# A change to a kernel

A Trainium2 kernel in Tile. Each change is traced through the code before it is run; then its result is given, and at the end why.

## The inputs

The reference program's inputs, by name, type and shape:

~~~text
L0_attn_x: float32 [2, 2048, 256]
L0_attn_Wq: float32 [256, 256]
L0_attn_bq: float32 [256]
L0_attn_Wk: float32 [256, 256]
L0_attn_bk: float32 [256]
L0_attn_Wv: float32 [256, 256]
L0_attn_bv: float32 [256]
L0_attn_Wo: float32 [256, 256]
L0_attn_bo: float32 [256]
L0_ffn_w_gate: float32 [704, 256]
L0_ffn_w_up: float32 [704, 256]
L0_ffn_w_down: float32 [256, 704]
~~~

## The kernel

This version passes the check below.

~~~python
from contextlib import ExitStack
import concourse.bass as bass
import concourse.tile as tile
from concourse import mybir
from concourse._compat import with_exitstack
from concourse.masks import make_identity
F32 = mybir.dt.float32
F32R = mybir.dt.float32r
BF16 = mybir.dt.bfloat16
I32 = mybir.dt.int32
AF = mybir.ActivationFunctionType
ALU = mybir.AluOpType
AX = mybir.AxisListType
PSUM = bass.MemoryType.PSUM
P = 128
N_HEAD = 16
HD = 16
SLOT = 32
STRIP = 64
GROUP = 4
NG = N_HEAD // GROUP
NDUO = N_HEAD // 2
AUG = HD + 1
ROPE_BASE = 2500
LN_EPS = 1e-5
NEG = -1.0e30
CH = 512
TPC = CH // P
BLOCK = 16
ORDERED = (
    mybir.EngineType.PE,
    mybir.EngineType.DVE,
    mybir.EngineType.Activation,
    mybir.EngineType.Pool,
)
MAGIC = 1.5 * 2.0**22
EXPONENT = 0x7F800000
NUDGE = 1.0 - 1.5 * 2.0**-23
def merged(*lists):
    lists = [x for x in lists if x]
    done = [0] * len(lists)
    out = []
    while any(d < len(x) for d, x in zip(done, lists)):
        i = min(
            (i for i in range(len(lists)) if done[i] < len(lists[i])),
            key=lambda i: (done[i] + 0.5) / len(lists[i]),
        )
        out.append(lists[i][done[i]])
        done[i] += 1
    return out
@with_exitstack
def layer_kernel(
    ctx: ExitStack,
    tc: tile.TileContext,
    x: bass.AP,
    wq: bass.AP,
    bq: bass.AP,
    wk: bass.AP,
    bk: bass.AP,
    wv: bass.AP,
    bv: bass.AP,
    wo: bass.AP,
    bo: bass.AP,
    w_gate: bass.AP,
    w_up: bass.AP,
    w_down: bass.AP,
    rope: bass.AP,
    out: bass.AP,
):
    nc = tc.nc
    B, T, E = x.shape
    I = w_gate.shape[0]
    NT = T // P
    NC = T // CH
    KE = E // P
    KI = -(-I // P)
    IH = I // 2
    NBLK = E // P
    DUOS = NDUO // NBLK
    HEADS = N_HEAD // NBLK
    const = ctx.enter_context(tc.tile_pool(name="const", bufs=1))
    qry = ctx.enter_context(tc.tile_pool(name="qry", bufs=5))
    spill = ctx.enter_context(
        tc.tile_pool(name="spill", bufs=4, space=bass.MemoryType.DRAM)
    )
    att = ctx.enter_context(tc.tile_pool(name="att", bufs=2))
    exps = ctx.enter_context(tc.tile_pool(name="exps", bufs=4))
    pre = ctx.enter_context(tc.tile_pool(name="pre", bufs=1))
    ffn = ctx.enter_context(tc.tile_pool(name="ffn", bufs=2))
    ps_s = ctx.enter_context(tc.tile_pool(name="ps_s", bufs=3, space=PSUM))
    ps_a = ctx.enter_context(tc.tile_pool(name="ps_a", bufs=1, space=PSUM))
    ps_m = ctx.enter_context(tc.tile_pool(name="ps_m", bufs=1, space=PSUM))
    ident = const.tile([P, P], F32, name="ident")
    make_identity(nc, ident)
    def triangle(name, sign):
        full = pre.tile([P, 2, P], F32, tag="t1", name="tri")
        nc.gpsimd.memset(full, 0.0)
        for strip in range(2):
            part = full[strip * STRIP : (strip + 1) * STRIP]
            nc.gpsimd.affine_select(
                out=part,
                in_=part,
                compare_op=ALU.is_ge,
                fill=NEG,
                base=0,
                pattern=[[-sign * STRIP, 2], [sign, P]],
                channel_multiplier=-sign,
            )
        t = const.tile([P, 2, P], BF16, name=name)
        nc.vector.tensor_copy(t, full)
        return t
    mask_q = triangle("mask_q", 1)
    mask_k = triangle("mask_k", -1)
    pick = const.tile([P, STRIP], BF16, name="pick")
    for strip in range(2):
        rows = slice(strip * STRIP, (strip + 1) * STRIP)
        nc.vector.tensor_copy(pick[rows], ident[rows, rows])
    less = []
    for d in range(2):
        flat = pre.tile([P, P], F32, tag="cs", name="flat")
        nc.gpsimd.memset(flat, 0.0)
        for h in range(2):
            r = STRIP * h + SLOT * d
            nc.gpsimd.memset(flat[r : r + SLOT], -1.0)
        t = const.tile([P, P], F32R, name=f"less{d}")
        nc.vector.tensor_copy(t, flat)
        less.append(t)
    minus_half = const.tile([P, 1], F32, name="minus_half")
    nc.gpsimd.memset(minus_half, -0.5)
    mslots = const.tile([P, TPC, GROUP, SLOT], F32, name="mslots")
    nc.gpsimd.memset(mslots, 0.0)
    bqk = const.tile([P, 2, 2, NBLK], F32, name="bqk")
    brows = pre.tile([4 * NBLK, P], F32, tag="xn", name="brows", bufs=3)
    for i, vec in enumerate((bq, bk)):
        plain = vec.rearrange("(n o) -> n o", n=NBLK)
        nc.scalar.dma_start(brows[i * NBLK : (i + 1) * NBLK], plain)
        rows = brows[(2 + i) * NBLK : (3 + i) * NBLK]
        for s in range(2):
            nc.scalar.dma_start(
                rows.rearrange("n (h s e) -> n h s e", s=2, e=HD // 2)[:, :, s],
                plain.rearrange("n (h s e) -> n h s e", s=2, e=HD // 2)[:, :, 1 - s],
            )
    bvb = const.tile([P, E], F32, name="bvb")
    bob = const.tile([P, E], F32, name="bob")
    nc.scalar.dma_start(bvb, bv.partition_broadcast(P))
    nc.scalar.dma_start(bob, bo.partition_broadcast(P))
    kTs, vs = {}, {}
    for c in range(NC):
        for blk in range(NBLK):
            kTs[c, blk] = const.tile([P, DUOS, CH], F32R, name=f"kT{c}_{blk}")
            v = const.tile([P, TPC * HEADS * AUG + HD], F32, name=f"v{c}_{blk}")
            vs[c, blk] = v
    wqkT = const.tile([P, KE, 2, 2, E], F32, name="wqkT")
    wvT = const.tile([P, KE, E], F32, name="wvT")
    woT = const.tile([P, KE, E], F32, name="woT")
    wgT = const.tile([P, KE, I], F32, name="wgT")
    wuT = const.tile([P, KE, I], F32, name="wuT")
    wdT = const.tile([P, KI, E], F32, name="wdT")
    def small(cols, name):
        return ps_m.tile([P, CH], F32, tag="pm", name=name)[:, :cols]
    last = {}
    seen = 0
    def in_order():
        nonlocal seen
        made = nc.cur_bb.bb.instructions
        new = []
        for ins in reversed(made):
            if len(new) == len(made) - seen:
                break
            new.append(ins)
        for ins in reversed(new):
            if ins.engine not in ORDERED:
                continue
            if ins.engine in last:
                tc.add_manual_dep(
                    ins,
                    last[ins.engine],
                    mybir.DependencyInfo(
                        mybir.DependencyClass.NoSync, mybir.DependencyReason.DATA
                    ),
                    reason="order of tracing",
                )
            last[ins.engine] = ins.name
        seen = len(made)
    def deviation(pool, src):
        stats = pool.tile([P, 6], F32, tag="stats", name="stats")
        mv = pool.tile([P, 2], F32, tag="mv", name="mv")
        ve = pool.tile([P, 1], F32, tag="ve", name="ve")
        rstd = pool.tile([P, 1], F32, tag="rstd", name="rstd")
        nc.vector.bn_stats(stats, src)
        nc.vector.bn_aggr(mv, stats)
        nc.gpsimd.tensor_scalar(ve, mv[:, 1:2], LN_EPS, 1.0, ALU.add, ALU.mult)
        nc.gpsimd.tensor_tensor(rstd, ve, minus_half, ALU.pow)
        return mv, rstd
    def normed(dst, src, mv, rstd):
        nc.vector.tensor_scalar(dst, src, mv[:, 0:1], rstd, ALU.subtract, ALU.mult)
    def fp4(src, engine=nc.gpsimd):
        r, n = src.shape
        nb = n // BLOCK
        def blocks(t):
            return t.rearrange("p (n k) -> p n k", k=BLOCK)
        def spread(t):
            return t.unsqueeze(2).to_broadcast([r, nb, BLOCK])
        scale = ffn.tile([P, nb], F32, tag=f"scale{n}", name="scale")[:r]
        def scaled():
            inv = ffn.tile([P, nb], F32, tag=f"inv{n}", name="inv")[:r]
            nc.vector.tensor_reduce(
                scale, blocks(src), AX.X, ALU.max, apply_absolute_value=True
            )
            nc.vector.tensor_scalar(scale, scale, 1.0 / 6.0, 1e-12, ALU.mult, ALU.max)
            nc.vector.reciprocal(inv, scale)
            nc.gpsimd.tensor_scalar(inv, inv, NUDGE, 1.0, ALU.mult, ALU.mult)
            engine.tensor_tensor(blocks(src), blocks(src), spread(inv), ALU.mult)
        def rounded():
            step = ffn.tile([P, n], F32, tag="step", name="step", bufs=1)[:r]
            nc.vector.tensor_scalar(
                step.bitcast(I32), src.bitcast(I32), EXPONENT, None, ALU.bitwise_and
            )
            nc.vector.tensor_scalar(step, step, 1.0, MAGIC, ALU.max, ALU.mult)
            engine.tensor_tensor(src, src, step, ALU.add)
            engine.tensor_tensor(src, src, step, ALU.subtract)
            engine.tensor_tensor(blocks(src), blocks(src), spread(scale), ALU.mult)
        return scaled, rounded
    def load_plain(w, tag):
        raw = pre.tile([P, KE, E], F32, tag=tag, name="wraw")
        nc.sync.dma_start(raw, w.rearrange("(r p) i -> p r i", p=P))
        return raw
    def transpose_plain(raw, put):
        pt = small(KE * E, "ptw").rearrange("p (k r o) -> p k r o", k=KE, r=KE)
        for k in range(KE):
            for r in range(KE):
                nc.tensor.transpose(pt[:, k, r, :], raw[:, r, k * P : (k + 1) * P], ident)
        put(pt.rearrange("p k r o -> p k (r o)"))
    def put_exchanged(i):
        def put(pt):
            nc.scalar.copy(wqkT[:, :, i, 0, :], pt)
            for k in range(KE):
                dst = wqkT[:, k, i, 1, :].rearrange("p (h s e) -> p h s e", s=2, e=HD // 2)
                src = pt[:, k].rearrange("p (h s e) -> p h s e", s=2, e=HD // 2)
                for s in range(2):
                    nc.scalar.copy(dst[:, :, s], src[:, :, 1 - s])
        return put
    def load_rounded(w, row, rows, col, cols, put):
        st = {}
        def load():
            raw = ffn.tile([P, E], F32, tag="xn", name="wr")[:rows, :cols]
            nc.sync.dma_start(raw, w[row : row + rows, col : col + cols])
            st["raw"] = raw
            st["scaled"], st["rounded"] = fp4(raw)
        def turn():
            pt = small(KE * P, "ptr").rearrange("p (k o) -> p k o", k=KE)
            for k in range(0, cols, P):
                n = min(P, cols - k)
                nc.tensor.transpose(
                    pt[:n, k // P, :rows], st["raw"][:, k : k + n], ident[:rows, :rows]
                )
            put(pt)
        return [
            (0, load),
            (3, lambda: st["scaled"]()),
            (2, lambda: st["rounded"]()),
            (4, turn),
        ]
    def weight_items():
        items = []
        for w, wT in ((w_gate, wgT), (w_up, wuT)):
            for row in range(0, I, P):
                rows = min(P, I - row)
                def put(pt, wT=wT, row=row, rows=rows):
                    nc.scalar.copy(wT[:, :, row : row + rows], pt[:, :, :rows])
                items.append(load_rounded(w, row, rows, 0, E, put))
        for row in range(0, E, P):
            for col in range(0, I, E):
                cols = min(E, I - col)
                def put(pt, row=row, col=col, cols=cols):
                    for k in range(0, cols, P):
                        n = min(P, cols - k)
                        nc.scalar.copy(
                            wdT[:n, (col + k) // P, row : row + P], pt[:n, k // P, :]
                        )
                items.append(load_rounded(w_down, row, P, col, cols, put))
        return items
    xnTs, qTs = {}, {}
    def norm_steps(b, c):
        st = {}
        def load(i):
            t = c * TPC + i
            if i == 0:
                xnTs[b, c] = pre.tile([P, KE, CH], F32, tag="xnT", name="xnT")
            st[i] = pre.tile([P, E], F32, tag="xn", name="xin", bufs=3)
            nc.sync.dma_start(st[i], x[b, t * P : (t + 1) * P, :])
        def spread(i):
            st[i] = st[i], *deviation(pre, st[i])
        def norm(i):
            st[i], *by = st[i]
            normed(st[i], st[i], *by)
        def turn(i):
            pt = small(KE * P, "ptx").rearrange("p (k o) -> p k o", k=KE)
            for k in range(KE):
                nc.tensor.transpose(pt[:, k, :], st[i][:, k * P : (k + 1) * P], ident)
            nc.scalar.copy(xnTs[b, c][:, :, i * P : (i + 1) * P], pt)
        steps = []
        for i in range(TPC + 3):
            for what, lag in ((turn, 3), (norm, 2), (spread, 1), (load, 0)):
                if 0 <= i - lag < TPC:
                    steps.append((1, lambda what=what, at=i - lag: what(at)))
        return steps
    def project_steps(b, c, blk):
        cols = slice(blk * P, (blk + 1) * P)
        st = {}
        def begin():
            st["cs"] = pre.tile([P, 2, CH], F32, tag="cs", name="cs")
            nc.sync.dma_start(
                st["cs"].rearrange("p s q -> p (s q)"),
                rope[:, c * 2 * CH : (c + 1) * 2 * CH],
            )
        def product(i):
            xnT = xnTs[b, c]
            pj = ps_s.tile([P, 2, CH], F32, tag="ps", name="pj")
            t1 = pre.tile([P, CH], F32, tag="t1", name="t1")
            t2 = pre.tile([P, CH], F32R, tag="t2", name="t2")
            for half in range(2):
                for k in range(KE):
                    nc.tensor.matmul(
                        pj[:, half, :],
                        lhsT=wqkT[:, k, i, half, cols],
                        rhs=xnT[:, k, :],
                        start=(k == 0),
                        stop=(k == KE - 1),
                    )
                nc.vector.scalar_tensor_tensor(
                    (t1, t2.bitcast(F32))[half],
                    pj[:, half, :],
                    bqk[:, half, i, blk : blk + 1],
                    st["cs"][:, half, :],
                    ALU.add,
                    ALU.mult,
                )
            nc.gpsimd.tensor_tensor(t1, t1, t2.bitcast(F32), ALU.add)
            st["turned"] = t1, t2
        def laid_out(i):
            t1, t2 = st["turned"]
            high = pre.tile([P, CH], F32R, tag="high", name="high")
            nc.scalar.copy(high, t1)
            nc.gpsimd.tensor_tensor(t2, t1, high.bitcast(F32), ALU.subtract)
            parts = spill.tile([DUOS, 2, 2, HD, CH], F32, tag="parts", name="parts")
            for part, src in enumerate((high, t2)):
                nc.sync.dma_start(
                    parts[:, :, part].rearrange("d h e q -> (d h) e q"), src.bitcast(F32)
                )
            per = DUOS // 2
            if i == 0:
                for half in range(2):
                    qTs[b, c, 2 * blk + half] = qry.tile(
                        [P, per, CH], F32R, tag="qT", name="qT"
                    )
            for h in range(2):
                for half in range(2):
                    at = STRIP * h + SLOT * half
                    if i == 0:
                        for pair in range(2):
                            nc.sync.dma_start(
                                qTs[b, c, 2 * blk + pair][at : at + SLOT].bitcast(F32),
                                parts[per * pair : per * (pair + 1), h].rearrange(
                                    "d s e q -> (s e) d q"
                                ),
                            )
                    else:
                        src = parts[:, h, half].rearrange("d e q -> e d q")
                        for twice in range(2):
                            to = at + HD * twice
                            nc.sync.dma_start(
                                kTs[c, blk][to : to + HD].bitcast(F32), src
                            )
        def values():
            if b == 0:
                nc.gpsimd.memset(vs[c, blk], 1.0)
            pv = small(CH, "pv").rearrange("p (i o) -> p i o", i=TPC)
            for i in range(TPC):
                for k in range(KE):
                    nc.tensor.matmul(
                        pv[:, i, :],
                        lhsT=xnTs[b, c][:, k, i * P : (i + 1) * P],
                        rhs=wvT[:, k, cols],
                        start=(k == 0),
                        stop=(k == KE - 1),
                    )
            nc.vector.tensor_tensor(
                vs[c, blk][:, : TPC * HEADS * AUG].rearrange(
                    "p (i h e) -> p i h e", i=TPC, e=AUG
                )[:, :, :, 1:],
                pv.rearrange("p i (h e) -> p i h e", e=HD),
                bvb[:, cols]
                .rearrange("p (h e) -> p h e", e=HD)
                .unsqueeze(1)
                .to_broadcast([P, TPC, HEADS, HD]),
                ALU.add,
            )
        return [
            (0, begin),
            (4, lambda: product(0)),
            (5, lambda: laid_out(0)),
            (4, lambda: product(1)),
            (5, lambda: laid_out(1)),
            (1, values),
        ]
    def strips(t, h, *rest):
        return t[(slice(STRIP * h, STRIP * (h + 1)), *rest)]
    def masked(sc, h, col, mask):
        for half in range(2):
            at = STRIP * half
            nc.tensor.matmul(
                sc[:, h, col + at : col + at + STRIP],
                lhsT=strips(mask, h, half),
                rhs=strips(pick, h),
                start=False,
                stop=(half == 1),
            )
    maxima = {}
    def max_steps(b, c, g):
        steps = []
        st = {}
        def one(i, kc, d):
            qT = qTs[b, c, g]
            kT = kTs[kc, g // 2]
            if "mx" not in st:
                st["mx"] = att.tile([P, TPC, 2, 2], F32, tag="mx", name="mx")
            if (kc, d) == (0, 0) and c:
                st["parts"] = att.tile([P, 2, 2, NC], F32, tag="parts", name="parts", bufs=3)
            duo = 2 * (g % 2) + d
            cols = CH if kc < c else (i + 1) * P
            sc = ps_s.tile([P, 2, CH], F32, tag="ps", name="sc")
            for h in range(2):
                nc.tensor.matmul(
                    sc[:, h, :cols],
                    lhsT=strips(qT, h, d, slice(i * P, (i + 1) * P)),
                    rhs=strips(kT, h, duo, slice(0, cols)),
                    start=True,
                    stop=(kc < c),
                )
            if kc == c:
                for h in range(2):
                    masked(sc, h, cols - P, mask_q)
            dst = st["mx"][:, i, :, d : d + 1] if c == 0 else st["parts"][:, :, d, kc : kc + 1]
            nc.vector.tensor_reduce(dst, sc[:, :, :cols], AX.X, ALU.max)
            if c and (kc, d) == (c, 1):
                nc.vector.tensor_reduce(
                    st["mx"][:, i].rearrange("p h d -> p (h d)"),
                    st["parts"][:, :, :, : c + 1].rearrange("p h d k -> p (h d) k"),
                    AX.X,
                    ALU.max,
                )
        def split():
            mx = st["mx"].rearrange("p i h d -> p i (h d)")
            nc.vector.tensor_copy(mslots[:, :, :, 0].bitcast(F32R), mx)
            nc.vector.tensor_tensor(mslots[:, :, :, 1], mx, mslots[:, :, :, 0], ALU.subtract)
        def turn():
            pt = small(CH, "ptm").rearrange("p (i q) -> p i q", i=TPC)
            for i in range(TPC):
                nc.tensor.transpose(
                    pt[:, i, :], mslots[:, i].rearrange("p s d -> p (s d)"), ident
                )
            mT = att.tile([P, CH], F32R, tag="mT", name="mT")
            nc.scalar.copy(mT, pt.rearrange("p i q -> p (i q)"))
            maxima[b, c, g] = mT
        for i in range(TPC):
            for kc in range(c + 1):
                for d in range(2):
                    steps.append(lambda i=i, kc=kc, d=d: one(i, kc, d))
        return steps, split, turn
    rows = {}
    def value_steps(b, c, g):
        nk = TPC * (c + 1)
        st = {}
        def offset(j):
            return max(0, j - TPC * c) * P
        def score(j, d):
            qT = qTs[b, c, g]
            kT = kTs[j // TPC, g // 2]
            mT = maxima[b, c, g]
            off = offset(j)
            duo = 2 * (g % 2) + d
            sc = ps_s.tile([P, 2, CH], F32, tag="ps", name="sx")
            ex = exps.tile([P, 2, CH], F32, tag="ex", name="ex")
            st[j, d] = ex
            jj = (j % TPC) * P
            for h in range(2):
                nc.tensor.matmul(
                    sc[:, h, off:],
                    lhsT=strips(kT, h, duo, slice(jj, jj + P)),
                    rhs=strips(qT, h, d, slice(off, CH)),
                    start=True,
                    stop=False,
                )
            for h in range(2):
                nc.tensor.matmul(
                    sc[:, h, off:],
                    lhsT=strips(less[d], h),
                    rhs=strips(mT, h, slice(off, CH)),
                    start=False,
                    stop=(j < TPC * c),
                )
            if j >= TPC * c:
                for h in range(2):
                    masked(sc, h, off, mask_k)
            nc.scalar.activation(ex[:, :, off:], sc[:, :, off:], AF.Exp, scale=HD**-0.5)
        def weigh(j):
            if j == 0:
                st["av"] = ps_a.tile([P, CH], F32, tag="av", name="av")
            v = vs[j // TPC, g // 2]
            off = offset(j)
            for d in range(2):
                for h in range(2):
                    s = 2 * d + h
                    at = ((j % TPC) * HEADS + GROUP * (g % 2) + s) * AUG
                    nc.tensor.matmul(
                        st["av"][SLOT * s : SLOT * (s + 1), off:],
                        lhsT=v[:, at : at + SLOT],
                        rhs=st[j, d][:, h, off:],
                        start=(j == 0),
                        stop=(j == nk - 1),
                    )
        def close():
            st["avs"] = att.tile([P, CH], F32, tag="avs", name="avs", bufs=1)
            nc.scalar.copy(st["avs"], st["av"])
        def divide():
            pt = small(CH, "pty").rearrange("p (i s d) -> p i s d", i=TPC, s=GROUP)
            for i in range(TPC):
                nc.tensor.transpose(
                    pt[:, i].rearrange("p s d -> p (s d)"),
                    st["avs"][:, i * P : (i + 1) * P],
                    ident,
                )
            den = att.tile([P, TPC, GROUP, 1], F32, tag="den", name="den")
            nc.vector.reciprocal(den, pt[:, :, :, 0:1])
            if g == 0:
                rows[b, c] = att.tile([P, TPC, E], F32, tag="y", name="y")
            wide = GROUP * HD
            nc.vector.tensor_tensor(
                rows[b, c][:, :, g * wide : (g + 1) * wide].rearrange(
                    "p i (s d) -> p i s d", d=HD
                ),
                pt[:, :, :, 1:AUG],
                den.to_broadcast([P, TPC, GROUP, HD]),
                ALU.mult,
            )
        steps = []
        for j in range(nk):
            for d in range(2):
                steps.append(lambda j=j, d=d: score(j, d))
            if j:
                steps.append(lambda j=j: weigh(j - 1))
        steps.append(lambda: weigh(nk - 1))
        steps.append(close)
        return steps, divide
    def transposed(src, dst):
        n = src.shape[1]
        for k0 in range(0, n, CH):
            pt = small(CH, "pth").rearrange("p (k o) -> p k o", o=P)
            full = min(TPC, (n - k0) // P)
            rest = min(CH, n - k0) - full * P
            for k in range(full + (rest > 0)):
                m = P if k < full else rest
                at = k0 + k * P
                nc.tensor.transpose(pt[:m, k, :], src[:, at : at + m], ident)
            k1 = k0 // P
            nc.scalar.copy(dst[:, k1 : k1 + full, :], pt[:, :full, :])
            if rest:
                nc.scalar.copy(dst[:rest, k1 + full, :], pt[:rest, full, :])
    def ffn_steps(b, c, i, last=False):
        st = {}
        t = c * TPC + i
        def load():
            st["x0"] = ffn.tile([P, E], F32, tag="x0", name="x0", bufs=1)
            nc.sync.dma_start(st["x0"], x[b, t * P : (t + 1) * P, :])
        def turn_attended():
            nc.gpsimd.tensor_tensor(st["x0"], st["x0"], bob, ALU.add)
            st["yT"] = ffn.tile([P, KE, P], F32, tag="xT", name="yT")
            transposed(rows[b, c][:, i, :], st["yT"])
        def attended():
            po = small(E, "po")
            for k in range(KE):
                nc.tensor.matmul(
                    po,
                    lhsT=st["yT"][:, k, :],
                    rhs=woT[:, k, :],
                    start=(k == 0),
                    stop=(k == KE - 1),
                )
            st["x1"] = ffn.tile([P, E], F32, tag="x1", name="x1", bufs=3)
            nc.vector.tensor_tensor(st["x1"], po, st["x0"], ALU.add)
            st["by"] = deviation(ffn, st["x1"])
        def scaled():
            st["xn"] = ffn.tile([P, E], F32, tag="xn", name="xf")
            normed(st["xn"], st["x1"], *st["by"])
            first, st["rounded"] = fp4(st["xn"])
            first()
        def turn_normed():
            st["xrT"] = ffn.tile([P, KE, P], F32, tag="xT", name="xrT")
            transposed(st["xn"], st["xrT"])
        def gated(wT, what):
            pg = ps_s.tile([P, 2, CH], F32, tag="ps", name="pg")
            for half in range(2):
                for k in range(KE):
                    nc.tensor.matmul(
                        pg[:, half, :IH],
                        lhsT=st["xrT"][:, k, :],
                        rhs=wT[:, k, half * IH : (half + 1) * IH],
                        start=(k == 0),
                        stop=(k == KE - 1),
                    )
            if what == "gate":
                st["h"] = ffn.tile([P, 2, IH], F32, tag="h", name="h")
                nc.scalar.activation(st["h"], pg[:, :, :IH], AF.Tanh, scale=0.5)
                nc.vector.scalar_tensor_tensor(
                    st["h"], st["h"], 1.0, pg[:, :, :IH], ALU.add, ALU.mult
                )
            else:
                nc.vector.scalar_tensor_tensor(
                    st["h"], pg[:, :, :IH], 0.5, st["h"], ALU.mult, ALU.mult
                )
        def scaled_gated():
            st["hf"] = st["h"].rearrange("p a n -> p (a n)")
            first, st["rounded"] = fp4(st["hf"], nc.vector if last else nc.gpsimd)
            first()
        def turn_gated():
            st["hrT"] = ffn.tile([P, KI, P], F32, tag="hrT", name="hrT", bufs=1)
            transposed(st["hf"], st["hrT"])
        def down():
            po = small(E, "pd")
            for k in range(KI):
                n = min(P, I - k * P)
                nc.tensor.matmul(
                    po,
                    lhsT=st["hrT"][:n, k, :],
                    rhs=wdT[:n, k, :],
                    start=(k == 0),
                    stop=(k == KI - 1),
                )
            nc.vector.tensor_tensor(st["x1"], po, st["x1"], ALU.add)
            nc.sync.dma_start(out[b, t * P : (t + 1) * P, :], st["x1"])
        return [
            (0, load),
            (3, turn_attended),
            (1.5, attended),
            (3, scaled),
            (2, lambda: st["rounded"]()),
            (4, turn_normed),
            (1.5, lambda: gated(wgT, "gate")),
            (2, lambda: gated(wuT, "up")),
            (2, scaled_gated),
            (3, lambda: st["rounded"]()),
            (6, turn_gated),
            (2.5, down),
        ]
    order = [(b, c) for b in range(B) for c in range(NC)]
    slots = NG * len(order)
    def run(steps):
        for step in steps:
            step()
            in_order()
    def placed(steps, lo, hi):
        lags = [lag for lag, _ in steps]
        lags[0] = 0
        at, out = 0, []
        for lag, step in zip(lags, (step for _, step in steps)):
            at += lag
            out.append((lo + (hi - lo) * at / max(sum(lags), 1), step))
        return out
    place = [0]
    for n in range(slots + 1):
        cost = 0.4 * (order[n // NG][1] + 1) if n < slots else 0
        if n:
            cost += 0.6 * (order[(n - 1) // NG][1] + 1)
        place.append(place[-1] + cost)
    main = []
    left, before, divides = [], [], []
    for n in range(slots + 1):
        now, end = [], []
        if n < slots:
            now, split, turn = max_steps(*order[n // NG], n % NG)
            end = [split]
        lead = now[: min(3, len(now) // 2)]
        steps = lead[:1] + left + lead[1:] + divides[n - 2 : n - 1] * (n > 1)
        steps += merged(now[len(lead) :], before) + end
        if n < slots:
            left = [turn]
            before, divide = value_steps(*order[n // NG], n % NG)
            divides.append(divide)
        else:
            steps.append(divides[-1])
        lo, hi = place[n : n + 2]
        main += [(lo + (hi - lo) * i / len(steps), step) for i, step in enumerate(steps)]
    side = []
    done = 0.1
    for m in range(1, NBLK * len(order)):
        k, blk = divmod(m, NBLK)
        at, use = place[2 * m - 2], place[2 * m]
        lo = max(done, at + 0.3 * (place[2 * m - 1] - at))
        hi = use - 0.5
        if blk == 0:
            side += placed(norm_steps(*order[k]), done, lo)
        steps = project_steps(*order[k], blk)
        if order[k][1] == 0 and k:
            free = place[2 * m - 1] + 0.01
            side += placed(steps[:4], lo, free - 0.1)
            side += placed(steps[4:], free, free + 0.3)
        else:
            side += placed(steps, lo, hi)
        done = hi
    items = weight_items()
    share = 8.0 / (len(items) + 1)
    for i, steps in enumerate(items):
        side += placed(steps, i * share, (i + 1.9) * share)
    raw_o = []
    side.append((0.2, lambda: raw_o.append(load_plain(wo, "h"))))
    side.append(
        (1.0, lambda: transpose_plain(raw_o[0], lambda pt: nc.scalar.copy(woT, pt)))
    )
    ready = [place[NG * k + NG + 1] + 0.4 for k in range(len(order) - 1)]
    ready[0] = max(ready[0], 8.2)
    end = place[slots]
    at = 0
    for k in range(len(order) - 1):
        lo = max(at, ready[k])
        last_k = NC - 1 if k < NC - 1 else len(order) - 1
        until = ready[last_k] if k < NC - 1 else end
        at = lo + (until - lo) / (last_k - k)
        if NG * k + 10 < slots:
            at = min(at, lo + (place[NG * k + 10] - lo) / 0.85)
        share = (at - lo) / TPC
        for i in range(TPC):
            side += placed(
                ffn_steps(*order[k], i), lo + i * share, lo + (i + 1.25) * share
            )
    rest = placed(norm_steps(*order[0]), 0, 1)
    run([rest[0][1], rest[1][1]])
    raw_q, raw_k = load_plain(wq, "t1"), load_plain(wk, "high")
    steps = project_steps(*order[0], 0)
    run([steps[0][1]])
    raw_v = load_plain(wv, "t2")
    transpose_plain(raw_q, put_exchanged(0))
    pt = small(4 * NBLK, "ptb")
    nc.tensor.transpose(pt, brows, ident[: 4 * NBLK, : 4 * NBLK])
    nc.scalar.copy(bqk.rearrange("p a b c -> p (a b c)"), pt)
    run(step for _, step in rest[2:])
    transpose_plain(raw_k, put_exchanged(1))
    transpose_plain(raw_v, lambda pt: nc.scalar.copy(wvT, pt))
    run(step for _, step in steps[1:])
    run(step for _, step in sorted(main + side, key=lambda at: at[0]))
    tail = []
    for i in range(TPC):
        tail += placed(ffn_steps(*order[-1], i, True), 9 * i, 9 * i + 28)
    run(step for _, step in sorted(tail, key=lambda at: at[0]))
def rope_table(t):
    import numpy as np
    half = HD // 2
    theta = np.float32(ROPE_BASE) ** (
        np.float32(-2.0) * np.arange(half, dtype=np.float32) / np.float32(HD)
    )
    theta = np.concatenate([theta, theta]).astype(np.float32)
    angle = np.arange(1, t + 1, dtype=np.float32)[:, None] * theta[None, :]
    sign = np.where(np.arange(HD) < half, -1.0, 1.0).astype(np.float32)
    both = np.stack([np.cos(angle), np.sin(angle) * sign], axis=1).astype(np.float32)
    both = both.reshape(t // CH, CH, 2, HD).transpose(3, 0, 2, 1).reshape(HD, -1)
    return np.ascontiguousarray(np.tile(both, (P // HD, 1)))
_INS = [
    "L0_attn_x",
    "L0_attn_Wq",
    "L0_attn_bq",
    "L0_attn_Wk",
    "L0_attn_bk",
    "L0_attn_Wv",
    "L0_attn_bv",
    "L0_attn_Wo",
    "L0_attn_bo",
    "L0_ffn_w_gate",
    "L0_ffn_w_up",
    "L0_ffn_w_down",
]
def kernel(**inputs):
    import numpy as _np
    import concourse.bacc as _bacc
    import concourse.tile as _tile
    from concourse import mybir as _mybir
    from concourse.bass_utils import run_bass_kernel_spmd as _run
    nc = _bacc.Bacc("TRN2", target_bir_lowering=False, num_devices=1)
    given = {name: _np.ascontiguousarray(inputs[name]) for name in _INS}
    shape = given["L0_attn_x"].shape
    given["rope"] = rope_table(shape[1])
    arrays, args = {}, []
    for name, a in given.items():
        arrays[f"in_{name}_dram"] = a
        args.append(
            nc.dram_tensor(
                f"in_{name}_dram", a.shape, _mybir.dt.from_np(a.dtype), kind="ExternalInput"
            ).ap()
        )
    args.append(
        nc.dram_tensor("out_0_dram", shape, _mybir.dt.float32, kind="ExternalOutput").ap()
    )
    with _tile.TileContext(nc) as tc:
        layer_kernel(tc, *args)
    r = _run(nc, [arrays], core_ids=[0])
    return r.results[0]["out_0_dram"]
~~~

## The check

Each version is built for the chip and then run in the instruction-level simulator with its race detector on. The run must end, and the outputs must be finite and agree with the reference within bounds. A version can fail by a data race, a semaphore race, a deadlock, NaN or inf, wrong values, a read of memory that it has not written, or a refusal by the build. The simulator fills memory that was never written with NaN and refuses most reads of bytes that still belong to an earlier tile. Tile gives a tile its slot at its first write; tiles of one tag take their slots in the order in which the code first writes them, while other ready work may be reordered; a deadlock over slots is found when the kernel is built.

## Change 1, to the kernel above

~~~diff
--- before.py
+++ after.py
@@ -93,7 +93,7 @@
     ident = const.tile([P, P], F32, name="ident")
     make_identity(nc, ident)
     def triangle(name, sign):
-        full = pre.tile([P, 2, P], F32, tag="t1", name="tri")
+        full = pre.tile([P, 2, P], F32, tag="xnT", name="tri")
         nc.gpsimd.memset(full, 0.0)
         for strip in range(2):
             part = full[strip * STRIP : (strip + 1) * STRIP]
@@ -194,7 +194,7 @@
         return mv, rstd
     def normed(dst, src, mv, rstd):
         nc.vector.tensor_scalar(dst, src, mv[:, 0:1], rstd, ALU.subtract, ALU.mult)
-    def fp4(src, engine=nc.gpsimd):
+    def fp4(src, engine=nc.gpsimd, step_of=None):
         r, n = src.shape
         nb = n // BLOCK
         def blocks(t):
@@ -212,7 +212,10 @@
             nc.gpsimd.tensor_scalar(inv, inv, NUDGE, 1.0, ALU.mult, ALU.mult)
             engine.tensor_tensor(blocks(src), blocks(src), spread(inv), ALU.mult)
         def rounded():
-            step = ffn.tile([P, n], F32, tag="step", name="step", bufs=1)[:r]
+            if step_of:
+                step = step_of("step")[:r, :n]
+            else:
+                step = ffn.tile([P, I], F32, tag="step", name="step", bufs=1)[:r, :n]
             nc.vector.tensor_scalar(
                 step.bitcast(I32), src.bitcast(I32), EXPONENT, None, ALU.bitwise_and
             )
@@ -243,7 +246,7 @@
     def load_rounded(w, row, rows, col, cols, put):
         st = {}
         def load():
-            raw = ffn.tile([P, E], F32, tag="xn", name="wr")[:rows, :cols]
+            raw = ffn.tile([P, E], F32, tag="xn", name="wr", bufs=2)[:rows, :cols]
             nc.sync.dma_start(raw, w[row : row + rows, col : col + cols])
             st["raw"] = raw
             st["scaled"], st["rounded"] = fp4(raw)
@@ -309,6 +312,8 @@
         cols = slice(blk * P, (blk + 1) * P)
         st = {}
         def begin():
+            if b == 0:
+                nc.gpsimd.memset(vs[c, blk], 1.0)
             st["cs"] = pre.tile([P, 2, CH], F32, tag="cs", name="cs")
             nc.sync.dma_start(
                 st["cs"].rearrange("p s q -> p (s q)"),
@@ -328,6 +333,7 @@
                         start=(k == 0),
                         stop=(k == KE - 1),
                     )
+            for half in range(2):
                 nc.vector.scalar_tensor_tensor(
                     (t1, t2.bitcast(F32))[half],
                     pj[:, half, :],
@@ -343,38 +349,25 @@
             high = pre.tile([P, CH], F32R, tag="high", name="high")
             nc.scalar.copy(high, t1)
             nc.gpsimd.tensor_tensor(t2, t1, high.bitcast(F32), ALU.subtract)
-            parts = spill.tile([DUOS, 2, 2, HD, CH], F32, tag="parts", name="parts")
+            per = DUOS // 2
+            parts = spill.tile([2, 2, 2, HD, DUOS, CH], F32, tag="parts", name="parts")
             for part, src in enumerate((high, t2)):
+                for twice in range(2):
+                    to = parts[:, twice, part] if i == 0 else parts[:, part, twice]
+                    nc.sync.dma_start(
+                        to.rearrange("h e d q -> d h e q"), src.bitcast(F32)
+                    )
+            rows = parts.rearrange("h r s e d q -> (h r s e) d q")
+            if i == 1:
+                nc.sync.dma_start(kTs[c, blk].bitcast(F32), rows)
+                return
+            for pair in range(2):
+                qT = qry.tile([P, per, CH], F32R, tag="qT", name="qT")
                 nc.sync.dma_start(
-                    parts[:, :, part].rearrange("d h e q -> (d h) e q"), src.bitcast(F32)
-                )
-            per = DUOS // 2
-            if i == 0:
-                for half in range(2):
-                    qTs[b, c, 2 * blk + half] = qry.tile(
-                        [P, per, CH], F32R, tag="qT", name="qT"
-                    )
-            for h in range(2):
-                for half in range(2):
-                    at = STRIP * h + SLOT * half
-                    if i == 0:
-                        for pair in range(2):
-                            nc.sync.dma_start(
-                                qTs[b, c, 2 * blk + pair][at : at + SLOT].bitcast(F32),
-                                parts[per * pair : per * (pair + 1), h].rearrange(
-                                    "d s e q -> (s e) d q"
-                                ),
-                            )
-                    else:
-                        src = parts[:, h, half].rearrange("d e q -> e d q")
-                        for twice in range(2):
-                            to = at + HD * twice
-                            nc.sync.dma_start(
-                                kTs[c, blk][to : to + HD].bitcast(F32), src
-                            )
+                    qT.bitcast(F32), rows[:, per * pair : per * (pair + 1), :]
+                )
+                qTs[b, c, 2 * blk + pair] = qT
         def values():
-            if b == 0:
-                nc.gpsimd.memset(vs[c, blk], 1.0)
             pv = small(CH, "pv").rearrange("p (i o) -> p i o", i=TPC)
             for i in range(TPC):
                 for k in range(KE):
@@ -570,12 +563,24 @@
     def ffn_steps(b, c, i, last=False):
         st = {}
         t = c * TPC + i
+        own = None
+        def token(slot, tag, bufs):
+            nonlocal own
+            if not last:
+                return ffn.tile([P, E], F32, tag=tag, name=tag, bufs=bufs)
+            if own is None:
+                own = qry.tile([P, TPC, E], F32, tag="qT", name="own")
+            return own[:, slot, :]
+        def wide(tag):
+            if not last:
+                return ffn.tile([P, KI * P], F32, tag=tag, name=tag, bufs=1)
+            return exps.tile([P, 2 * CH], F32, tag="ex", name=tag)[:, : KI * P]
         def load():
-            st["x0"] = ffn.tile([P, E], F32, tag="x0", name="x0", bufs=1)
+            st["x0"] = token(0, "x0", 1)
             nc.sync.dma_start(st["x0"], x[b, t * P : (t + 1) * P, :])
         def turn_attended():
             nc.gpsimd.tensor_tensor(st["x0"], st["x0"], bob, ALU.add)
-            st["yT"] = ffn.tile([P, KE, P], F32, tag="xT", name="yT")
+            st["yT"] = token(1, "xT", 2).rearrange("p (k o) -> p k o", k=KE)
             transposed(rows[b, c][:, i, :], st["yT"])
         def attended():
             po = small(E, "po")
@@ -587,16 +592,18 @@
                     start=(k == 0),
                     stop=(k == KE - 1),
                 )
-            st["x1"] = ffn.tile([P, E], F32, tag="x1", name="x1", bufs=3)
+            st["x1"] = token(2, "x1", 2)
             nc.vector.tensor_tensor(st["x1"], po, st["x0"], ALU.add)
             st["by"] = deviation(ffn, st["x1"])
         def scaled():
-            st["xn"] = ffn.tile([P, E], F32, tag="xn", name="xf")
+            st["xn"] = token(3, "xn", 2)
             normed(st["xn"], st["x1"], *st["by"])
-            first, st["rounded"] = fp4(st["xn"])
+            first, st["rounded"] = fp4(
+                st["xn"], step_of=(lambda _: token(0, "x0", 1)) if last else None
+            )
             first()
         def turn_normed():
-            st["xrT"] = ffn.tile([P, KE, P], F32, tag="xT", name="xrT")
+            st["xrT"] = token(1, "xT", 2).rearrange("p (k o) -> p k o", k=KE)
             transposed(st["xn"], st["xrT"])
         def gated(wT, what):
             pg = ps_s.tile([P, 2, CH], F32, tag="ps", name="pg")
@@ -610,7 +617,7 @@
                         stop=(k == KE - 1),
                     )
             if what == "gate":
-                st["h"] = ffn.tile([P, 2, IH], F32, tag="h", name="h")
+                st["h"] = wide("h")[:, :I].rearrange("p (a n) -> p a n", a=2)
                 nc.scalar.activation(st["h"], pg[:, :, :IH], AF.Tanh, scale=0.5)
                 nc.vector.scalar_tensor_tensor(
                     st["h"], st["h"], 1.0, pg[:, :, :IH], ALU.add, ALU.mult
@@ -621,11 +628,15 @@
                 )
         def scaled_gated():
             st["hf"] = st["h"].rearrange("p a n -> p (a n)")
-            first, st["rounded"] = fp4(st["hf"], nc.vector if last else nc.gpsimd)
+            first, st["rounded"] = fp4(
+                st["hf"], nc.vector if last else nc.gpsimd, wide if last else None
+            )
             first()
         def turn_gated():
-            st["hrT"] = ffn.tile([P, KI, P], F32, tag="hrT", name="hrT", bufs=1)
-            transposed(st["hf"], st["hrT"])
+            st["hrT"] = wide("hrT").rearrange("p (k o) -> p k o", k=KI)
+            transposed(st["hf"][:, :CH], st["hrT"])
+        def turn_rest():
+            transposed(st["hf"][:, CH:], st["hrT"][:, TPC:, :])
         def down():
             po = small(E, "pd")
             for k in range(KI):
@@ -651,7 +662,8 @@
             (2, scaled_gated),
             (3, lambda: st["rounded"]()),
             (6, turn_gated),
-            (2.5, down),
+            (1, turn_rest),
+            (1.5, down),
         ]
     order = [(b, c) for b in range(B) for c in range(NC)]
     slots = NG * len(order)
@@ -674,15 +686,18 @@
             cost += 0.6 * (order[(n - 1) // NG][1] + 1)
         place.append(place[-1] + cost)
     main = []
-    left, before, divides = [], [], []
+    left, before, behind, divides = [], [], [], []
     for n in range(slots + 1):
         now, end = [], []
         if n < slots:
             now, split, turn = max_steps(*order[n // NG], n % NG)
             end = [split]
-        lead = now[: min(3, len(now) // 2)]
-        steps = lead[:1] + left + lead[1:] + divides[n - 2 : n - 1] * (n > 1)
-        steps += merged(now[len(lead) :], before) + end
+        lead = merged(now[:4], behind)
+        late = 8 if n < slots else 0
+        values = before[: len(before) - late]
+        behind = before[len(before) - late :]
+        steps = lead + left + divides[n - 2 : n - 1] * (n > 1)
+        steps += merged(now[4:], values) + end
         if n < slots:
             left = [turn]
             before, divide = value_steps(*order[n // NG], n % NG)
@@ -702,9 +717,9 @@
             side += placed(norm_steps(*order[k]), done, lo)
         steps = project_steps(*order[k], blk)
         if order[k][1] == 0 and k:
-            free = place[2 * m - 1] + 0.01
+            free = (place[2 * m - 1] + place[2 * m]) / 2
             side += placed(steps[:4], lo, free - 0.1)
-            side += placed(steps[4:], free, free + 0.3)
+            side += placed(steps[4:], free, free + 0.2)
         else:
             side += placed(steps, lo, hi)
         done = hi
@@ -713,11 +728,11 @@
     for i, steps in enumerate(items):
         side += placed(steps, i * share, (i + 1.9) * share)
     raw_o = []
-    side.append((0.2, lambda: raw_o.append(load_plain(wo, "h"))))
+    side.append((0.2, lambda: raw_o.append(load_plain(wo, "high"))))
     side.append(
         (1.0, lambda: transpose_plain(raw_o[0], lambda pt: nc.scalar.copy(woT, pt)))
     )
-    ready = [place[NG * k + NG + 1] + 0.4 for k in range(len(order) - 1)]
+    ready = [(place[NG * k + NG + 1] + place[NG * k + NG + 2]) / 2 for k in range(len(order) - 1)]
     ready[0] = max(ready[0], 8.2)
     end = place[slots]
     at = 0
@@ -733,24 +748,29 @@
             side += placed(
                 ffn_steps(*order[k], i), lo + i * share, lo + (i + 1.25) * share
             )
-    rest = placed(norm_steps(*order[0]), 0, 1)
-    run([rest[0][1], rest[1][1]])
-    raw_q, raw_k = load_plain(wq, "t1"), load_plain(wk, "high")
-    steps = project_steps(*order[0], 0)
-    run([steps[0][1]])
+    rest = [step for _, step in norm_steps(*order[0])]
+    run([rest[0]])
+    raw_q = load_plain(wq, "t1")
+    run(rest[1:3])
+    steps = [step for _, step in project_steps(*order[0], 0)]
+    raw_k = load_plain(wk, "high")
+    run([steps[0]])
     raw_v = load_plain(wv, "t2")
     transpose_plain(raw_q, put_exchanged(0))
     pt = small(4 * NBLK, "ptb")
     nc.tensor.transpose(pt, brows, ident[: 4 * NBLK, : 4 * NBLK])
     nc.scalar.copy(bqk.rearrange("p a b c -> p (a b c)"), pt)
-    run(step for _, step in rest[2:])
+    run(rest[3:])
     transpose_plain(raw_k, put_exchanged(1))
+    run([steps[1]])
     transpose_plain(raw_v, lambda pt: nc.scalar.copy(wvT, pt))
-    run(step for _, step in steps[1:])
+    run(steps[2:])
     run(step for _, step in sorted(main + side, key=lambda at: at[0]))
     tail = []
+    at = [0, 0, 1.5, 5.5, 8, 11, 12, 14.5, 17.3, 20, 26.7, 27.2, 28.2]
     for i in range(TPC):
-        tail += placed(ffn_steps(*order[-1], i, True), 9 * i, 9 * i + 28)
+        for n, (_, step) in enumerate(ffn_steps(*order[-1], i, True)):
+            tail.append((at[n] + i * (3.5 if n < 6 else 9.5), step))
     run(step for _, step in sorted(tail, key=lambda at: at[0]))
 def rope_table(t):
     import numpy as np
~~~

### Trace

1. The hunks in order.
- `triangle`: `full` moves from `pre` tag "t1" to "xnT".
- `fp4`: gains `step_of`; the default step becomes `[P, I]`, sliced.
- `load_rounded`: `bufs=2` is written out.
- `begin`: takes over the memset of `vs[c, blk]` from `values`.
- `product`: both matmul halves come before both DVE operations.
- `laid_out`: DRAM `parts` is reshaped; one load fills kT and two fill qT.
- `ffn_steps`: `token`/`wide` use tags qT and ex in the tail; `turn_rest` is added.
- Main schedule: `behind` carries the last 8 value steps over; `free` and `ready` move.
- `load_plain(wo, "h")` becomes `load_plain(wo, "high")`.
- Prologue order changes, and the tail gets explicit places.

2. Sizes. HEADS * HD must fill a block of P columns, so NBLK = 2, E = 256, KE = 2, DUOS = 4 and per = 2. `pre` has bufs=1 unless stated. "high", "t1" and "t2" each hold 512 elements per partition; `wraw` is `[P, 2, 256]`, also 512. The move of `wo` to "high" adds no space.

3. Tag "xnT" for `full`. Two triangles of 256 elements per partition use one slot in turn, each copied out by `nc.vector.tensor_copy(t, full)` before the first `xnT`. Nothing later reads `full`. Closed.

4. Memset in `begin`. Does it still precede the value write? `begin` is step 0 and `values` step 5 of the same list, both writing `vs[c, blk]`, a const tile. The memset is written under `b == 0` as before, so column 0 of each head stays 1.0. Closed.

5. `laid_out`. Old query rows were 64h + 32half + 16part + e. The new `parts[:, twice, part]` has dims h, r=twice, s=part, e, and `(h r s e)` gives the same number. Old key rows were 64h + 32part + 16twice + e; the new `parts[:, part, twice]` gives that too. Row 127 is h=r=s=1, e=15 in both. Every element of `parts` is written by the four stores (part × twice) before `rows` is loaded. Closed.

6. Prologue. `product(0)` is now traced before `transpose_plain(raw_v, ...)`, and `raw_v` holds tag "t2". Does DVE's write of the new t2 wait in a cycle? It waits for PE's transposes of `raw_v`. Those follow the `product(0)` matmuls on PE and need the pm slot, which ACT's copies of `raw_k`'s transpose release. Neither needs that DVE write. No cycle here. `raw_q` (t1) and `raw_k` (high) are transposed before `product(0)`.

7. Main schedule. With no value steps (n = 0), `before[:0 - 8]` is an empty list, which is harmless. For c = 0 a value list has 8 scores, 4 weighs and a close: 13 steps, of which 5 run in the slot and 8 in the next slot's `lead`. `divides[n-2]` comes after that `lead`, hence after `close`. At n = slots `late` is 0, and nothing is dropped. Closed.

8. `wo` under "high". Does another "high" tile come between the load and its transposes? Places: place[0] = 0, place[1] = 0.4, and the n=1 cost is 0.4 + 0.6, so place[2] = 1.4. For m = 1 (k = 0, blk = 1): `at` = 0, `use` = 1.4, `lo` = max(0.1, 0.12) = 0.12, `hi` = 0.9. Since k = 0, the `else` branch applies: `placed(steps, lo, hi)`. The lags are 0, 4, 5, 4, 5, 1, summing to 19:
- `begin` 0.12
- `product(0)` 0.284
- `laid_out(0)` 0.489
- `product(1)` 0.654
- `laid_out(1)` 0.859
- `values` 0.9

The load of `wo` stands at 0.2 and its transposes at 1.0. So the `high` tiles of block 1 fall at 0.489 and 0.859, inside the life of `raw_o`.

9. What holds the slot? Tag "high" has one slot. `raw_o`'s DMA is its earlier first write, and first writes of one tag keep code order, so `raw_o` gets it. `nc.scalar.copy(high, t1)` at 0.489 then waits for the release of `raw_o`, whose last readers are the `nc.tensor.transpose(pt[:, k, r, :], raw[...], ident)` calls at 1.0.

10. Can those transposes run ahead? They write `small(KE * E, "ptw")`, tag "pm", bufs=1. At 0.9 `values` wrote `pv` under the same tag, so `ptw` follows the release of `pv`. The reader of `pv` is the `nc.vector.tensor_tensor(vs[c, blk]...)` add. `in_order` chains DVE by `add_manual_dep` in tracing order, so that add stands behind `product(1)`'s `scalar_tensor_tensor` at 0.654.

11. Can that DVE write proceed? It writes a new `t1`, tag "t1", one slot, held by `product(0)`'s t1. That tile is read by `nc.scalar.copy(high, t1)` and by `nc.gpsimd.tensor_tensor(t2, t1, high...)`, so it is released only after the copy of step 9. The loop: transposes of `wo` → pm slot → add of `pv` → `product(1)` on DVE → t1 slot → copy into `high` → high slot → transposes of `wo`. No line breaks it. The old tag "h" in `pre` had no other user there, so the old code had no such edge.

12. Correction check: could the scheduler delay the `wo` DMA past the copies, the sync queue not being in ORDERED? First writes of a tag keep code order, so the DMA still comes first. The loop stands for any T, because only c = 0 entered the places.

13. Tail. `own` is 4 × 256 elements, as large as qT's 2 × 512; four owns fit 5 slots once the queries are released. Its slots: 0 is x0 then the step, 1 yT then xrT, 2 x1, 3 xn; each reuse follows its last reader. Tag "ex" has 4 slots. At hrT1 (36.2) h1 and h2 are live while step1 (29.5) and hrT0 (28.2) are finished, so a free slot remains under free-pool allocation. Thirteen places meet thirteen steps. No fault in the tail's scheduling.

14. Weighing. Layout, memset and tail hold as far as their lines show. The move of `wo` to the single slot of "high" makes a circular wait independent of timing, met when slots are assigned at the build. The forecast is a deadlock over slots.

Verdict before the run: it deadlocks (chance of passing: 4 in 100).

### Result

The version deadlocked.

~~~text
DeadlockException: Deadlock detected!
Tile wr_503 (needed by I-504, InstDMACopy from kernel.py::250) is waiting for a slot of tag 'xn' of pool 'ffn' (bufs=2); all of that tag's slots are held by wr_321, wr_412.
Tile x0_2742 (needed by I-2743, InstDMACopy from kernel.py::580) is waiting for a slot of tag 'x0' (without tag= or offset=, a tile's tag is its name) of pool 'ffn' (bufs=1); all of that tag's slots are held by x0_2273.
Tile xin_657 (needed by I-658, InstDMACopy from kernel.py::294) is waiting for a slot of tag 'xn' of pool 'pre' (bufs=3); all of that tag's slots are held by xin_543, xin_578, xin_614.
Tile cs_768 (needed by I-769, InstDMACopy from kernel.py::318) is waiting for a slot of tag 'cs' (without tag= or offset=, a tile's tag is its name) of pool 'pre' (bufs=1); all of that tag's slots are held by cs_341.
Tile high_429 (needed by I-430, InstTensorCopy from kernel.py::350) is waiting for a slot of tag 'high' (without tag= or offset=, a tile's tag is its name) of pool 'pre' (bufs=1); all of that tag's slots are held by wraw_359.
Tile t1_458 (needed by I-464, InstTensorScalarPtr from kernel.py::337) is waiting for a slot of tag 't1' (without tag= or offset=, a tile's tag is its name) of pool 'pre' (bufs=1); all of that tag's slots are held by t1_384.
If the tiles on a line above must be live at the same time, raise bufs= for their tag or give some of them another tag.
  line 822, in kernel: with _tile.TileContext(nc) as tc:
~~~

## Trying a fix

Steps 8 to 11 found this fault. In the message, high_429 waits for the one slot of tag 'high', held by wraw_359, which is raw_o; t1_458 waits for t1_384. These are the copy and the product(1) write of step 11. The load of wo must therefore stand after block 1's projection.

~~~diff
--- before.py
+++ after.py
@@ -729,7 +729,7 @@
         side += placed(steps, i * share, (i + 1.9) * share)
     raw_o = []
-    side.append((0.2, lambda: raw_o.append(load_plain(wo, "high"))))
+    side.append((0.95, lambda: raw_o.append(load_plain(wo, "high"))))
     side.append(
-        (1.0, lambda: transpose_plain(raw_o[0], lambda pt: nc.scalar.copy(woT, pt)))
+        (1.5, lambda: transpose_plain(raw_o[0], lambda pt: nc.scalar.copy(woT, pt)))
     )
     ready = [(place[NG * k + NG + 1] + place[NG * k + NG + 2]) / 2 for k in range(len(order) - 1)]
~~~

Block 1 ends at 0.9, and the next projection begins no earlier than place[2] + 0.3 = 1.7. The life of raw_o from 0.95 to 1.5 lies between them, so its load waits only on earlier traced work. woT is first read after 8.2. No space is added. The risk is a hidden second fault in the single-buffered ffn tags or the carried value steps; their lifetimes appear to fit, so a pass is likely. Chance of passing: 85 in 100.

The patched version was refused by the build.

~~~text
ValueError: Unable to balance aps with more than 3 dims for APs parts_274 and high_271 with shapes [4, 2, 16, 512] and [128, 1, 1, 512]; aps [[512, 4], [131072, 2], [2048, 16], [1, 512]] and [[512, 128], [1, 1], [1, 1], [1, 512]]
  Generated at kernel.py:357
  line 822, in kernel: with _tile.TileContext(nc) as tc:
~~~

### A second try, on top of the first

The deadlock is gone, and a fault that it hid now shows: a store from high_271 into parts_274 cannot be balanced in 3 dims. The store `to.rearrange("h e d q -> d h e q")` has steps 512 for d, 131072 for h and 2048 for e, then q. With d innermost but for q in `parts`, d and h do not merge, so the side in DRAM keeps 4 dims. The change's new shape `[2, 2, 2, HD, DUOS, CH]` set it off; the old d, h order merged. The store of t2 and both i branches share the slip. A repair must merge d with h in the stores and, to keep the single loads, h, r, s, e in the loads. Putting d outermost does both and keeps the single loads; splitting the stores would add DMAs.

~~~diff
--- before.py
+++ after.py
@@ -351,12 +351,12 @@
             nc.gpsimd.tensor_tensor(t2, t1, high.bitcast(F32), ALU.subtract)
             per = DUOS // 2
-            parts = spill.tile([2, 2, 2, HD, DUOS, CH], F32, tag="parts", name="parts")
+            parts = spill.tile([DUOS, 2, 2, 2, HD, CH], F32, tag="parts", name="parts")
             for part, src in enumerate((high, t2)):
                 for twice in range(2):
-                    to = parts[:, twice, part] if i == 0 else parts[:, part, twice]
+                    to = parts[:, :, twice, part] if i == 0 else parts[:, :, part, twice]
                     nc.sync.dma_start(
-                        to.rearrange("h e d q -> d h e q"), src.bitcast(F32)
+                        to.rearrange("d h e q -> (d h) e q"), src.bitcast(F32)
                     )
-            rows = parts.rearrange("h r s e d q -> (h r s e) d q")
+            rows = parts.rearrange("d h r s e q -> (h r s e) d q")
             if i == 1:
                 nc.sync.dma_start(kTs[c, blk].bitcast(F32), rows)
~~~

A store now has steps 32768 over the 8 values of (d h), 512 over e and 1 over q, the form of the old store. A load has 512 over 128 rows, 65536 over d and 1 over q. Both stay at 3 dims. The row numbers and the tile's size are unchanged, and four stores still fill it. What remains is a fault beyond these DMAs, such as a lifetime in the tail, so a pass is likely. Chance of passing: 87 in 100.

The patched version passed the check.

The runs confirm that both build faults are gone. The patched version, not run on a chip, passed as a whole, so no hunk is proven alone. The patch cures both and keeps "high" for `wo`, but gives up the overlap of its load with block 1's projection. Two uses of "must" are too strong: "must therefore stand after block 1's projection" (a free tag would serve) and "must merge d with h" (stores split by d would serve).

## Why change 1 failed

In a one-slot tag, no read of the earlier tile may stand behind that tag's next first write through the engine chains, which `in_order` fixes in tracing order, and the waits between engines. A read that is only traced later is allowed: the transposes of `raw_v` in "t2" are traced after `product(0)`, and wait for none of its writes on DVE. This follows from the check's statement on slots, the code's bufs and `in_order`. Before the change, "h" in `pre` had no other user, so the load at 0.2 and the transposes at 1.0 could stand on both sides of block 1's copies.

The second fault has its own rule, given by the build's refusal in the first try: the two sides of a DMA have to balance in at most 3 dims. A `rearrange` may name the right elements and still leave too many dims, since neighbouring dims with counts above 1 merge only where one's step equals the next one's step times its count. The old stores met this with `(d h)`, because d stood directly outside h in `parts` once `part` was fixed.

On a chip. The build stops while the instructions are being ordered, so no program exists and nothing reaches a chip.

The trace in hindsight. Steps 8 to 11 decided the first fault, and the places they give recount rightly. The message confirms the 'high' and 't1' edges; the 'pm' edge of step 10 is read from the code alone. The trace missed a shorter loop: `turn` copies `mT` on ACT at 0.667, behind the copy into `high` at 0.489. The matmuls of `score(0, 0)` at 0.733 read `mT`, which stops PE before `pv` is written at 0.9 and before the transposes of `wo`.

Step 5 had the row numbers right, and the patched version keeps them, but it closed `laid_out` without counting the dims of a store. Step 14 then let the layout stand, and the trace named no second fault. The prologue order of step 6, the memset, the main schedule and the tail (steps 4, 7 and 13) are kept in the patched version, which passed.

To carry over. When a staging tile is moved to another tag, place its load and its last reader among that tag's other first writes in tracing order. With one slot, a first write between them deadlocks if the engine chains put the last reader behind it. When the layout of a DMA's target changes, count the dims left after merging as well as the addresses.
